# A change to a kernel

A Trainium2 kernel in raw Bass for eight cores. Each change is traced through the code before it is run; then its result is given, and at the end why.

## The inputs

From the reference program:

~~~python
kernel_name = 'mk_recurrent_d1_jaxref_1024_83c431'
def setup_inputs(seed: int = 0):
    np.random.seed(seed)
    _w = jnp.asarray
    def _L0_attn_setup():
        import jax, jax.numpy as jnp
        import numpy as np
        D_MODEL = 1024
        NHEAD = 16
        HEAD_DIM = D_MODEL // NHEAD
        WINDOW = 128
        BATCH = 2
        SEQ = 4096
        def _sliding_window_attention(q, k, v, window):
            B, H, S, D = q.shape
            W = window
            nc = S // W
            qc = q.reshape(B, H, nc, W, D)
            kb = k.reshape(B, H, nc, W, D)
            vb = v.reshape(B, H, nc, W, D)
            kprev = jnp.pad(kb, ((0, 0), (0, 0), (1, 0), (0, 0), (0, 0)))[:, :, :-1]
            vprev = jnp.pad(vb, ((0, 0), (0, 0), (1, 0), (0, 0), (0, 0)))[:, :, :-1]
            k2 = jnp.concatenate([kprev, kb], axis=3)
            v2 = jnp.concatenate([vprev, vb], axis=3)
            scores = jnp.einsum('bhcid,bhcjd->bhcij', qc, k2) / jnp.sqrt(jnp.asarray(D, dtype=q.dtype))
            i = jnp.arange(W)[:, None]
            j = jnp.arange(2 * W)[None, :]
            band = (j >= i + 1) & (j <= i + W)
            c = jnp.arange(nc)[:, None, None]
            valid = band[None] & ((c > 0) | (j[None] >= W))
            neg_inf = jnp.asarray(-jnp.inf, dtype=scores.dtype)
            scores = jnp.where(valid[None, None], scores, neg_inf)
            attn = jax.nn.softmax(scores, axis=-1)
            out = jnp.einsum('bhcij,bhcjd->bhcid', attn, v2)
            return out.reshape(B, H, S, D)
        key = jax.random.key(seed)
        kx, kq, kk, kv, ko = jax.random.split(key, 5)
        scale = 0.02
        return {'x': jax.random.normal(kx, (BATCH, SEQ, D_MODEL), dtype=jnp.float32), 'Wq': jax.random.normal(kq, (D_MODEL, D_MODEL), dtype=jnp.float32) * scale, 'Wk': jax.random.normal(kk, (D_MODEL, D_MODEL), dtype=jnp.float32) * scale, 'Wv': jax.random.normal(kv, (D_MODEL, D_MODEL), dtype=jnp.float32) * scale, 'Wo': jax.random.normal(ko, (D_MODEL, D_MODEL), dtype=jnp.float32) * scale}
    _L0_attn_in = _L0_attn_setup()
    def _L0_ffn_setup():
        import jax, jax.numpy as jnp
        import numpy as np
        INT8_MAX = 127.0
        def _absmax_scale(x, axes):
            amax = jnp.max(jnp.abs(x), axis=axes, keepdims=True)
            return jnp.maximum(amax, 1e-12) / INT8_MAX
        key = jax.random.key(seed)
        k1, k2 = jax.random.split(key)
        lhs = jax.random.normal(k1, (4, 8192, 1024), dtype=jnp.float32)
        rhs = jax.random.normal(k2, (1024, 1024), dtype=jnp.float32)
        return {'lhs': lhs, 'rhs': rhs}
    _L0_ffn_in = _L0_ffn_setup()
    _d = {
        "L0_attn_x": _L0_attn_in["x"],
        "L0_attn_Wq": _L0_attn_in["Wq"],
        "L0_attn_Wk": _L0_attn_in["Wk"],
        "L0_attn_Wv": _L0_attn_in["Wv"],
        "L0_attn_Wo": _L0_attn_in["Wo"],
        "L0_ffn_rhs": _L0_ffn_in["rhs"],
    }
    _x0 = _d["L0_attn_x"]
    _d["L0_attn_x"] = jax.random.normal(jax.random.fold_in(jax.random.key(seed), 1), (16, 2048, 1024), dtype=_x0.dtype)
    del _x0
    return _d
~~~

## The kernel

This version passes the check below. Parts that the changes do not touch are left out, as marked.

~~~python
import numpy as np
import ml_dtypes
import concourse.bass as bass
import concourse.mybir as mybir
from concourse.bass_utils import run_bass_kernel_spmd
from contextlib import ExitStack
F32 = mybir.dt.float32
BF16 = mybir.dt.bfloat16
AF = mybir.ActivationFunctionType
ALU = mybir.AluOpType
AX = mybir.AxisListType
MAGIC = 12582912.0
NC = 32
NSEQ = 16
D = 1024
VW = 16 * 65
XS, XR, QLR, VR, NSM = 4, 3, 6, 6, 6
MEAN, VAR, VE, Y0, YT, RSTD, AMAX, MX, LSH, REC, SQN, BNS = 0, 1, 2, 3, 4, 5, 6, 7, 8, 9, 10, 12
SMW = 24
C_MAGIC, C_NHALF, C_RST, C_RAM, C_RSC, C_RS = 144, 146, 148, 156, 164, 176
NPRE, NTL = 6, 4
class Tokens:
    def __init__(self, named=None):
        self.count = {}
        self.named = named if named is not None else {}
        self.emit = named is not None
    def add(self, sem, n, tag):
        c = self.count.get(sem, 0) + n
        self.count[sem] = c
        if tag is not None:
            self.named[(sem, tag)] = c
def halves(k, *idx):
    return [(k, i, h) for i in idx for h in range(2)]
def slot_gaps(c):
    s = c // 2
    x = [("KQ"[c % 2 == 0], s + 1, g) for g in range(4)]
    v, f, o = halves("V", c + 2), halves("F", c), halves("O", c - 1)
    if c < 2:
        v = halves("V", c + 4)
        return [v[:1], [], v[1:], []]
    if c == 2:
        o0 = halves("O", 0)
        return [x[:2], x[2:] + o0[:1], o0[1:] + o[:1], o[1:] + f]
    if c == 3:
        return [x[:2], x[2:], f[:1], f[1:] + o]
    if c == NC - 2:
        return [f[:1], f[1:], o[:1], o[1:]]
    if c == NC - 1:
        return [f[:1], f[1:], o[:1] + [("TA", c, 0)], o[1:] + [("TA", c, 1)]]
    return [x[:2], x[2:] + v[:1], v[1:] + f[:1], f[1:] + o]
def pe_order():
    one = lambda gs: [("G", [g], range(8)) for g in gs]
    ks = lambda k, s: [(k, s, g) for g in range(4)]
    out = one(halves("TX", 0, 1))
    out += [("G", ks("Q", 0), range(5))] + one(halves("TX", 2)) + [("G", ks("Q", 0), range(5, 7))]
    out += one(halves("TX", 3)) + [("G", ks("Q", 0), range(7, 8))]
    out += one(ks("Q", 1)) + one(halves("TL", 0, 1))
    out += [("G", ks("K", 0), range(8))] + one(halves("TL", 2))
    out += one(ks("K", 1)) + one(halves("TL", 3))
    for h in range(2):
        out += one(halves("TR", *range(4 * h, 4 * h + 4)) + [("RS", 0, h), ("F", 0, h), ("F", 1, h)])
    out += [("G", halves("V", 0, 1), range(8))]
    out += one(halves("TX", 4) + halves("V", 2) + halves("TX", 5) + halves("V", 3))
    for c in range(NC):
        for b, gap in enumerate(slot_gaps(c)):
            out.append(("S", c, b))
            if b:
                out.append(("A", c, b - 1))
            elif c:
                out.append(("A", c - 1, 3))
            out += one(gap)
    last = halves("O", NC - 1)
    out += [("A", NC - 1, 3)] + one([("TA", NC - 1, 2)])
    out += [("G", [g], range(6)) for g in last] + one([("TA", NC - 1, 3)])
    out += [("G", [g], range(6, 8)) for g in last]
    return out
def evacuator(g):
    k, i, h = g
    if k in ("TX", "TL", "TR"):
        return "av"[h == 0]
    return "v" if k in "FO" else "a"
def build():
    nc = bass.Bass("TRN2", target_bir_lowering=False)
    dram = lambda n, shp, dt, k="ExternalInput": nc.dram_tensor(n, shp, dt, kind=k).ap()
    x_h = dram("x", [NC * 128, D], F32)
# ... lines 86 to 89 left out
    y_h = dram("y", [NC * 128, D], F32, "ExternalOutput")
    order = pe_order()
    groups = list(dict.fromkeys(g for o in order if o[0] == "G" for g in o[1]))
    early = [g for g in groups if g[0] in ("TX", "TL", "TR", "RS")]
    bank, before = {}, {}
    for r, gs in enumerate(([g for g in groups if g not in early], early)):
        for i, g in enumerate(gs):
            bank[g] = 4 * r + i % 4
            if i >= 4:
                before[g] = gs[i - 4]
    with ExitStack() as es:
        sb = lambda n, cols, dt: es.enter_context(nc.sbuf_tensor(n, [128, cols], dt))
# ... lines 102 to 109 left out
        qt = [sb(f"qt{i}", 2048, BF16) for i in range(2)]
        kt = [sb(f"kt{i}", 2048, BF16) for i in range(2)]
        vv = [sb(f"vv{i}", VW, BF16) for i in range(VR)]
        ee = [sb(f"ee{i}", 1024, BF16) for i in range(4)]
        ao = [sb(f"ao{i}", 1024, BF16) for i in range(2)]
        aot = [sb(f"aot{i}", 1024, BF16) for i in range(2)]
# ... lines 116 to 122 left out
        sm = sb("sm", 192, F32)
        ps = lambda n, cols: es.enter_context(nc.psum_tensor(n, [128, cols], F32))
        pj = [ps(f"pj{i}", 512) for i in range(4)]
        psc = ps("psc", 1024)
        pav = [ps(f"pav{i}", 512) for i in range(2)]
        banks = [p[:] for p in pj + pav] + [psc[:, 0:512], psc[:, 512:1024]]
# ... lines 129 to 133 left out
        S = {n: es.enter_context(nc.semaphore("s_" + n)) for n in names}
# ... lines 135 to 137 left out
        def op(fn, sem=None, tag=None, n=1):
            if tok[0].emit:
                i = fn()
                if sem is not None:
                    i.then_inc(S[sem], n)
            if sem is not None:
                tok[0].add(sem, n, tag)
        def need(eng, sem, tag):
            if tok[0].emit:
                eng.wait_ge(S[sem], tok[0].named[(sem, tag)])
        def landed(eng, sem, nth):
            if tok[0].emit:
                eng.wait_ge(S[sem], 16 * (nth + 1))
        def own(eng, sem):
            if tok[0].emit:
                eng.wait_ge(S[sem], tok[0].count[sem])
        def col(c, k, n=1):
            b = (c % NSM) * SMW + k
            return sm[:, b:b + n]
        def view(t, off, *dims):
            return bass.AP(t, off, [[t.shape[1], 128]] + [list(d) for d in dims])
        stage = [gg[0], gg[1], zb, tb, xr[0], xr[1], xr[2], tb]
        rst_bf = [aot[0], aot[1], ao[0], ao[1]]
        def emptied(eng, g):
            need(eng, evacuator(g), ("ev",) + g)
        def load_x(sync, c):
            if c >= XS:
                need(sync, "v", ("ql", c - XS))
            op(lambda: sync.dma_start(xs[c % XS][:], x_h[c * 128:(c + 1) * 128, :]), f"lx{c % XS}", c, 16)
        def load_xr(sync, c):
# ... lines 168 to 179 left out
        def t_ql(sync, c):
            need(sync, "v", ("ql", c))
            if c >= QLR:
                need(sync, "t", ("F", c - QLR, 1))
            op(lambda: sync.dma_start_transpose(view(qlt[c % QLR], 0, (128, 8), (1, 128)),
                                                view(qlr[c % 2], 0, (128, 8), (1, 128))), f"tql{c % 2}", c, 16)
        def t_ao(sync, c):
            need(sync, "v", ("norm", c, 3))
            need(sync, "t", ("O", c - 2, 1) if c >= 2 else ("TR", 4 + c, 1))
            op(lambda: sync.dma_start_transpose(view(aot[c % 2], 0, (128, 8), (1, 128)),
                                                view(ao[c % 2], 0, (128, 8), (1, 128))), f"tao{c % 2}", c, 16)
        def store(sync, c):
            need(sync, "p", ("add", c, 1))
            op(lambda: sync.dma_start(y_h[c * 128:(c + 1) * 128, :], xr[c % XR][:]), f"st{c % XR}", c, 16)
        def store_last(sync):
            c = NC - 1
            for h, sem in enumerate((f"st{c % XR}", "stl")):
                need(sync, "pv"[h], ("add", c, h))
                op(lambda h=h: sync.dma_start(y_h[c * 128:(c + 1) * 128, h * 512:(h + 1) * 512],
                                              xr[c % XR][:, h * 512:(h + 1) * 512]), sem, c, 16)
        def load_rh(sync, i):
            if i == 7:
                need(sync, "p", ("rcast", 3))
            op(lambda: sync.dma_start(stage[i][:], rhst_h[i * 128:(i + 1) * 128, :]), f"rh{i % 7}", i, 16)
        def emit_sync(sync):
            for c in range(4):
                load_x(sync, c)
            landed(sync, "wk5", 0)
            for i in range(8):
                load_rh(sync, i)
            for c in range(4, 7):
                load_x(sync, c)
            for c in range(NC):
                if c:
                    t_ao(sync, c - 1)
                if 2 <= c < NC - 5:
                    load_x(sync, c + 5)
                if c:
                    load_xr(sync, c - 1)
                if c >= 2:
                    store(sync, c - 2)
                if 2 <= c < NC - 4:
                    t_xn(sync, c + 4)
                if c < NC - 4:
                    t_ql(sync, c + 4)
            load_xr(sync, NC - 1)
            store(sync, NC - 2)
            store_last(sync)
            for i in range(XR):
                landed(sync, f"st{i}", (NC - 1 - i) // XR)
            landed(sync, "stl", 0)
        def bn(v, c):
            landed(v, f"lx{c % XS}", c // XS)
            for h in range(2):
                op(lambda h=h: v.bn_stats(col(c, BNS + 6 * h, 6), xs[c % XS][:, h * 512:(h + 1) * 512]), "v")
            own(v, "v")
            op(lambda: v.bn_aggr(col(c, MEAN, 2), col(c, BNS, 12)), "v", ("bn", c))
        def ev_t(eng, g):
# ... lines 238 to 249 left out
            n = 256 if k == "TA" else 512
            src = banks[bank[g]][:, 0:n // 2].bitcast(BF16).rearrange("p (k t) -> p k t", t=128)
            if evacuator(g) == "v":
                op(lambda: eng.tensor_copy(dst, src), "v", ("ev",) + g)
            else:
                op(lambda: eng.copy(dst, src), "a", ("ev",) + g)
        def xn(v, c):
            need(v, "p", ("rstd", c))
            if 2 <= c < NPRE + 2:
                need(v, "t", ("TX", c - 2, 1))
            elif c >= 2:
                landed(v, f"txn{c % 2}", (c - 2 - NPRE) // 2)
            op(lambda: v.tensor_scalar(xnr[c % 2][:], xs[c % XS][:], col(c, MEAN), col(c, RSTD),
                                       ALU.subtract, ALU.mult), "v", ("xn", c))
        def amax(v, c):
            need(v, "a", ("cen", c))
            op(lambda: v.reduce_max(col(c, AMAX), xs[c % XS][:], AX.X, apply_absolute_value=True), "v")
            need(v, "p", ("rstd", c))
            own(v, "v")
            op(lambda: v.tensor_scalar(col(c, MX), col(c, AMAX), col(c, RSTD), 1e-12, ALU.mult, ALU.max), "v")
            own(v, "v")
            op(lambda: v.reciprocal(col(c, REC), col(c, MX)), "v")
            op(lambda: v.tensor_scalar_mul(col(c, LSH), col(c, MX), 0.5 / 127.0), "v", ("lsh", c))
            own(v, "v")
            op(lambda: v.tensor_scalar(col(c, SQN), col(c, REC), -127.0, col(c, RSTD), ALU.mult, ALU.mult),
               "v", ("sq", c))
        def ql(v, c):
            need(v, "a", ("qp", c))
            if 2 <= c < NTL + 2:
                need(v, "t", ("TL", c - 2, 1))
            elif c >= 2:
                landed(v, f"tql{c % 2}", (c - 2 - NTL) // 2)
            op(lambda: v.tensor_scalar(qlr[c % 2][:], xs[c % XS][:], -MAGIC, None, ALU.add), "v", ("ql", c))
# ... lines 283 to 294 left out
        def norm(v, c, b):
# ... lines 296 to 303 left out
            op(lambda: v.tensor_tensor(view(ao[c % 2], b * 256, (64, 4), (1, 64)), view(p, 0, (66, 4), (1, 64)),
                                       bass.AP(sm, C_RS + 4 * (b % 2), [[192, 128], [1, 4], [0, 64]]), ALU.mult),
               "v", ("norm", c, b))
        def zev(v, c, h):
            need(v, "t", ("F", c, h))
            if c == 0:
                emptied(v, ("RS", 0, h))
                need(v, "p", ("rcast", 3))
            else:
                need(v, "v", ("g", c - 1, h))
            op(lambda: v.scalar_tensor_tensor(zz[h], banks[bank["F", c, h]], col(c, LSH),
                                              rsb[:, h * 512:(h + 1) * 512], ALU.mult, ALU.mult),
               "v", ("ev", "F", c, h))
        def gate(v, c, h):
            need(v, "a", ("tanh", c, h))
            g = gg[c % 2][:, h * 512:(h + 1) * 512]
            op(lambda: v.scalar_tensor_tensor(g, g, 1.0, zz[h], ALU.add, ALU.mult), "v", ("g", c, h))
        def t1(v, c, h):
            need(v, "t", ("O", c, h))
            need(v, "v", ("g", c, h))
            need(v, "p", ("add", c - 1, h) if c else ("rcast", 7))
            op(lambda: v.tensor_tensor(tt[h], banks[bank["O", c, h]], gg[c % 2][:, h * 512:(h + 1) * 512],
                                       ALU.mult), "v", ("ev", "O", c, h))
        def add_last(v):
# ... lines 328 to 331 left out
            op(lambda: v.tensor_tensor(r, tt[1], r, ALU.add), "v", ("add", c, 1))
        def rabs(v, i):
            landed(v, f"rh{i % 7}", i // 7)
            op(lambda: v.reduce_max(sm[:, C_RAM + i:C_RAM + i + 1], stage[i][:], AX.X,
                                    apply_absolute_value=True), "v")
        def rscale(v, i):
            ram, rsc, rst = [sm[:, o + i:o + i + 2] for o in (C_RAM, C_RSC, C_RST)]
            own(v, "v")
            op(lambda: v.tensor_scalar(ram, ram, 1e-12, None, ALU.max), "v")
            own(v, "v")
            op(lambda: v.reciprocal(rsc, ram), "v")
            op(lambda: v.tensor_scalar_mul(rst, ram, 1.0 / 127.0), "v")
            own(v, "v")
            op(lambda: v.tensor_scalar_mul(rsc, rsc, 127.0), "v", ("rsc", i))
        def rdiag(v, h):
            need(v, "v", ("rsc", 4 * h + 2))
            if h == 0:
                landed(v, "li", 0)
            op(lambda: v.tensor_tensor(view(rsb, h * 512, (128, 4), (1, 128)), view(ident, 0, (0, 4), (1, 128)),
                                       bass.AP(sm, C_RST + 4 * h, [[192, 128], [1, 4], [0, 128]]), ALU.mult),
               "v", ("rdiag", h))
        def evac_v(v, g):
            k, i, h = g
            if k == "F":
                zev(v, i, h)
            elif k == "O":
                t1(v, i, h)
            elif evacuator(g) == "v":
                ev_t(v, g)
        def emit_vector(v):
            op(lambda: v.memset(sm[:, C_MAGIC:C_MAGIC + 1], MAGIC), "v")
            op(lambda: v.memset(sm[:, C_NHALF:C_NHALF + 1], -0.5), "v", ("const", 0))
            op(lambda: v.memset(ones[:], 1.0), "v", ("const", 1))
            for i in range(VR):
                op(lambda i=i: v.memset(view(vv[i], 64, (65, 16)), 1.0), "v", ("ones", i))
            bn(v, 0)
            bn(v, 1)
            xn(v, 0)
            xn(v, 1)
            evac_v(v, ("TX", 0, 0))
            evac_v(v, ("TX", 1, 0))
            bn(v, 2)
            bn(v, 3)
            xn(v, 2)
            xn(v, 3)
            amax(v, 0)
            evac_v(v, ("TX", 2, 0))
            evac_v(v, ("TX", 3, 0))
            ql(v, 0)
            amax(v, 1)
            ql(v, 1)
            amax(v, 2)
            evac_v(v, ("TL", 0, 0))
            ql(v, 2)
            amax(v, 3)
            evac_v(v, ("TL", 1, 0))
            ql(v, 3)
            evac_v(v, ("TL", 2, 0))
            rabs(v, 0)
            rabs(v, 1)
            rscale(v, 0)
            evac_v(v, ("TL", 3, 0))
            rabs(v, 2)
            rabs(v, 3)
            rscale(v, 2)
            rdiag(v, 0)
            evac_v(v, ("TR", 0, 0))
            evac_v(v, ("TR", 1, 0))
            rabs(v, 4)
            evac_v(v, ("TR", 2, 0))
            rabs(v, 5)
            rscale(v, 4)
            evac_v(v, ("TR", 3, 0))
            rabs(v, 6)
            zev(v, 0, 0)
            rabs(v, 7)
            rscale(v, 6)
            rdiag(v, 1)
            gate(v, 0, 0)
            zev(v, 1, 0)
            evac_v(v, ("TR", 4, 0))
            evac_v(v, ("TR", 5, 0))
            gate(v, 1, 0)
            evac_v(v, ("TR", 6, 0))
            evac_v(v, ("TR", 7, 0))
            bn(v, 4)
            zev(v, 0, 1)
            xn(v, 4)
            gate(v, 0, 1)
            zev(v, 1, 1)
            bn(v, 5)
            xn(v, 5)
            gate(v, 1, 1)
            evac_v(v, ("TX", 4, 0))
            evac_v(v, ("TX", 5, 0))
            extra = {(0, 1): [(amax, 4)], (0, 3): [(ql, 4)], (1, 1): [(amax, 5)], (1, 3): [(ql, 5)]}
            held, gates = None, []
            for c in range(NC):
                ln = 2 <= c < NC - 4
                for b, gap in enumerate(slot_gaps(c)):
                    if held:
                        evac_v(v, held)
                        if held[0] == "F":
                            gates.append(held[1:])
# ... lines 436 to 464 left out
            add_last(v)
        def cen(a, c):
            need(a, "v", ("bn", c))
            need(a, "v", ("xn", c))
            op(lambda: a.activation(xs[c % XS][:], xs[c % XS][:], AF.Identity, scale=-1.0, bias=col(c, MEAN)),
               "a", ("cen", c))
        def qp(a, c):
            need(a, "v", ("sq", c))
            op(lambda: a.activation(xs[c % XS][:], xs[c % XS][:], AF.Copy, scale=col(c, SQN), bias=MAGIC),
               "a", ("qp", c))
        def rq(a, i):
            need(a, "v", ("rsc", i - i % 2))
            st = stage[i]
            op(lambda: a.activation(st[:], st[:], AF.Copy, scale=sm[:, C_RSC + i:C_RSC + i + 1], bias=MAGIC),
               "a", ("rq", i))
        def ev_qk(a, k, s, g):
            need(a, "t", (k, s, g))
            dst = (qt if k == "Q" else kt)[s % 2]
            op(lambda: a.copy(dst[:, g * 512:(g + 1) * 512], banks[bank[k, s, g]]), "a", ("ev", k, s, g))
        def ev_v(a, c, h):
            need(a, "t", ("V", c, h))
            if h == 0 and c < VR:
                need(a, "v", ("ones", c))
            op(lambda: a.copy(view(vv[c % VR], h * 8 * 65, (65, 8), (1, 64)),
                              view(pj[bank["V", c, h]], 0, (64, 8), (1, 64))), "a", ("ev", "V", c, h))
        def ex(a, c, b):
            need(a, "t", ("S", c, b))
            if c:
                need(a, "t", ("A", c - 1, b))
            if c % NSEQ:
                o, i = ee[b][:], psc[:]
            else:
                o, i = view(ee[b], 128, (256, 4), (1, 128)), view(psc, 128, (256, 4), (1, 128))
            op(lambda: a.activation(o, i, AF.Exp, scale=0.125), "a", ("exp", c, b))
        def th(a, c, h):
            need(a, "v", ("ev", "F", c, h))
            if c >= 2:
                need(a, "v", ("ev", "O", c - 2, h))
            op(lambda: a.activation(gg[c % 2][:, h * 512:(h + 1) * 512], zz[h][:], AF.Tanh), "a", ("tanh", c, h))
        def evac_a(a, g):
            k, i, h = g
            if k in ("Q", "K"):
                ev_qk(a, *g)
            elif k == "V":
                ev_v(a, i, h)
            elif k == "RS":
                need(a, "t", g)
                op(lambda: a.copy(rsb[:, h * 512:(h + 1) * 512], banks[bank[g]]), "a", ("ev",) + g)
            elif evacuator(g) == "a":
                ev_t(a, g)
        def emit_scalar(a):
# ... lines 516 to 518 left out
            need(a, "v", ("const", 0))
            evac_a(a, ("TX", 0, 1))
            cen(a, 0)
            evac_a(a, ("TX", 1, 1))
            cen(a, 1)
            cen(a, 2)
            qp(a, 0)
            cen(a, 3)
            evac_a(a, ("TX", 2, 1))
            qp(a, 1)
            evac_a(a, ("TX", 3, 1))
            for g in range(4):
                ev_qk(a, "Q", 0, g)
            qp(a, 2)
            for g in range(4):
                ev_qk(a, "Q", 1, g)
            evac_a(a, ("TL", 0, 1))
            qp(a, 3)
            evac_a(a, ("TL", 1, 1))
            for g in range(4):
                ev_qk(a, "K", 0, g)
            evac_a(a, ("TL", 2, 1))
            for g in range(4):
                ev_qk(a, "K", 1, g)
            rq(a, 0)
            rq(a, 1)
            evac_a(a, ("TL", 3, 1))
            rq(a, 2)
            rq(a, 3)
            for i in range(3):
                evac_a(a, ("TR", i, 1))
            rq(a, 4)
            evac_a(a, ("TR", 3, 1))
            evac_a(a, ("RS", 0, 0))
            rq(a, 5)
            th(a, 0, 0)
            rq(a, 6)
            rq(a, 7)
            th(a, 1, 0)
            for i in range(4, 8):
                evac_a(a, ("TR", i, 1))
            evac_a(a, ("RS", 0, 1))
            th(a, 0, 1)
            cen(a, 4)
            th(a, 1, 1)
            cen(a, 5)
            for g in halves("V", 0, 1) + [("TX", 4, 1)] + halves("V", 2) + [("TX", 5, 1)]:
                evac_a(a, g)
            for g in halves("V", 3):
                evac_a(a, g)
            extra = {(0, 2): 4, (1, 2): 5}
            tanhs = []
            for c in range(NC):
                ln = 2 <= c < NC - 4
                for b, gap in enumerate(slot_gaps(c)):
                    ex(a, c, b)
                    for g in tanhs:
                        th(a, *g)
                    if ln and b == 1:
                        cen(a, c + 4)
                    if ln and b == 2:
                        qp(a, c + 4)
                    if (c, b) in extra:
                        qp(a, extra[c, b])
                    for g in gap:
                        evac_a(a, g)
                    tanhs = [g[1:] for g in gap if g[0] == "F"]
            for b in (2, 3):
                evac_a(a, ("TA", NC - 1, b))
        def group_steps(t, g):
            k, i, j = g
            p = banks[bank[g]]
            if k == "RS":
                yield [lambda: t.matmul(p, ones[:], rsb[:, j * 512:(j + 1) * 512], start=True, stop=True)]
            elif k[0] == "T":
                src = {"TX": xnr, "TL": qlr, "TA": ao}.get(k)
                src, n = (src[i % 2], 4 if k != "TA" else 2) if src else (rst_bf[i % 4], 4)
                o = p[:, 0:n * 64].bitcast(BF16)
                yield [(lambda m=m: t.transpose(o[:, m * 128:(m + 1) * 128],
                                                src[:, (j * n + m) * 128:(j * n + m + 1) * 128], ident[:]))
                       for m in range(n)]
            elif k in "QK":
                w = wq if k == "Q" else wk
                for kc in range(8):
                    yield [(lambda kc=kc, m=m: t.matmul(
                        p[:, m * 256:(m + 1) * 256],
                        w[:, kc * 1024 + (2 * j + m) * 128:kc * 1024 + (2 * j + m + 1) * 128],
                        xnt[i % 2][:, kc * 256:(kc + 1) * 256],
                        start=(kc == 0 and m == 0), stop=(kc == 7), skip_group_check=True)) for m in range(2)]
            else:
                src, off, step, w = {"V": (xnt[(i // 2) % 2], (i % 2) * 128, 256, wv), "F": (qlt[i % QLR], 0, 128, qrhs),
                                     "O": (aot[i % 2], 0, 128, wo)}[k]
                for kc in range(8):
                    yield [lambda kc=kc: t.matmul(p[:], src[:, off + kc * step:off + kc * step + 128],
                                                  w[:, kc * 1024 + j * 512:kc * 1024 + (j + 1) * 512],
                                                  start=(kc == 0), stop=(kc == 7))]
        def pe_ready(t, g):
            k, i, j = g
            if g in before:
                emptied(t, before[g])
            if k == "TX" and j == 0:
                if i == 0:
                    landed(t, "li", 0)
                need(t, "v", ("xn", i))
            if k == "TL" and j == 0:
                need(t, "v", ("ql", i))
            if k == "TR" and j == 0:
                need(t, "p", ("rcast", i))
            if k == "RS":
                need(t, "v", ("rdiag", j))
            if k == "TA":
                need(t, "v", ("norm", i, j))
            chunks = [2 * i, 2 * i + 1] if k in "QK" else [i] if k == "V" else []
            for c in chunks if j == 0 else []:
                if c < NPRE:
                    for h in range(2):
                        emptied(t, ("TX", c, h))
                else:
                    landed(t, f"txn{c % 2}", (c - NPRE) // 2)
            if k == "F":
                if j == 0 and i >= NTL:
                    landed(t, f"tql{i % 2}", (i - NTL) // 2)
                for h in range(2):
                    if j == 0 and i < NTL:
                        emptied(t, ("TL", i, h))
                    if i == 0:
                        emptied(t, ("TR", 4 * j + 3, h))
            if k == "O" and j == 0:
                if i == NC - 1:
                    emptied(t, ("TA", i, 2))
                else:
                    landed(t, f"tao{i % 2}", i // 2)
                if i == 0:
                    for kc in range(8):
                        landed(t, f"wo{kc}", 0)
        def pe_groups(t, gs, ks):
            for g in gs:
                if ks[0] == 0:
                    pe_ready(t, g)
                elif g == ("O", NC - 1, 0):
                    emptied(t, ("TA", NC - 1, 3))
            steps = [list(group_steps(t, g)) for g in gs]
            first = gs[0] in (("Q", 0, 0), ("K", 0, 0), ("V", 0, 0))
            for kc in ks:
                if first:
                    landed(t, f"w{gs[0][0].lower()}{kc}", 0)
                for g, st in zip(gs, steps):
                    if kc >= len(st):
                        continue
                    for n, f in enumerate(st[kc]):
                        last = kc == len(st) - 1 and n == len(st[kc]) - 1
                        op(f, "t" if last else None, g)
        def pe_scores(t, c, b):
            if b:
                need(t, "a", ("exp", c, b - 1))
            elif c:
                need(t, "a", ("exp", c - 1, 3))
            else:
                for g in early[-4:]:
                    emptied(t, g)
            if b == 0 and c % 2 == 0:
                for k in "QK":
                    need(t, "a", ("ev", k, c // 2, 3))
            s, o = c // 2, (c % 2) * 128
            todo = []
            for m in (2 * b, 2 * b + 1):
                for part in range(2):
                    if part == 0 and c % NSEQ == 0:
                        continue
                    kk, ko = (kt[s % 2], o) if part else ((kt[s % 2], 0) if c % 2 else (kt[(s + 1) % 2], 128))
# ... lines 689 to 696 left out
        def pe_av(t, c, b):
            need(t, "v", ("mask", c, b))
            if b >= 2:
                need(t, "v", ("norm", c, b - 2))
            elif c:
                need(t, "v", ("norm", c - 1, b + 2))
            if b == 0:
                need(t, "a", ("ev", "V", c, 1))
            e, p = ee[b], pav[b % 2]
            todo = []
            for n in range(4):
                h = 4 * b + n
                e0 = (h % 2) * 512 + (n // 2) * 256
                vc = vv[c % VR][:, h * 65:h * 65 + 65]
                vp = vv[(c - 1) % VR][:, h * 65:h * 65 + 65]
                out = p[:, n * 66:n * 66 + 65]
                both = c % NSEQ != 0
                if both:
                    todo.append(lambda out=out, e0=e0, vp=vp: t.matmul(out, e[:, e0:e0 + 128], vp,
                                                                      start=True, stop=False))
                todo.append(lambda out=out, e0=e0, vc=vc, both=both: t.matmul(
                    out, e[:, e0 + 128:e0 + 256], vc, start=not both, stop=True))
            for n, f in enumerate(todo):
                op(f, "t" if n == len(todo) - 1 else None, ("A", c, b))
        def emit_tensor(t):
            for o in order:
                if o[0] == "G":
                    pe_groups(t, o[1], o[2])
                elif o[0] == "S":
                    pe_scores(t, o[1], o[2])
                else:
                    pe_av(t, o[1], o[2])
        def rstd(p, c):
            need(p, "v", ("bn", c))
            if c == 0:
                need(p, "v", ("const", 0))
            nh = sm[:, C_NHALF:C_NHALF + 1]
            op(lambda: p.tensor_scalar(col(c, VE), col(c, VAR), 1e-5, 1.0, ALU.add, ALU.mult), "p")
            own(p, "p")
            op(lambda: p.tensor_tensor(col(c, Y0), col(c, VE), nh, ALU.pow), "p")
            own(p, "p")
            op(lambda: p.tensor_tensor(col(c, YT), col(c, Y0), col(c, VE), ALU.mult), "p")
            own(p, "p")
            op(lambda: p.tensor_tensor(col(c, YT), col(c, YT), col(c, Y0), ALU.mult), "p")
            own(p, "p")
            op(lambda: p.tensor_scalar(col(c, YT), col(c, YT), -0.5, 1.5, ALU.mult, ALU.add), "p")
            own(p, "p")
            op(lambda: p.tensor_tensor(col(c, RSTD), col(c, YT), col(c, Y0), ALU.mult), "p", ("rstd", c))
        def add(p, c, h):
            need(p, "v", ("ev", "O", c, h))
            if h == 0:
                landed(p, f"lr{c % XR}", c // XR)
            r = xr[c % XR][:, h * 512:(h + 1) * 512]
            op(lambda: p.tensor_tensor(r, tt[h], r, ALU.add), "p", ("add", c, h))
        def rcast(p, i):
            need(p, "a", ("rq", i))
            if i >= 4:
                need(p, "t", ("TR", i - 4, 1))
            op(lambda: p.tensor_scalar(rst_bf[i % 4][:], stage[i][:], -MAGIC, 1.0, ALU.add, ALU.mult),
               "p", ("rcast", i))
        def load_w(p, w, rows):
            t, src = (wq, wk, wv, wo)[w], w_hs[w]
            for kc in rows:
                op(lambda kc=kc: p.dma_start(t[:, kc * 1024:(kc + 1) * 1024], src[kc * 128:(kc + 1) * 128, :]),
                   f"w{'qkvo'[w]}{kc}", 0, 16)
        def emit_gpsimd(p):
            load_w(p, 0, range(4))
            rstd(p, 0)
            rstd(p, 1)
            load_w(p, 0, range(4, 8))
            load_w(p, 1, range(3))
            rstd(p, 2)
            rstd(p, 3)
            load_w(p, 1, range(3, 8))
            rcast(p, 0)
            rcast(p, 1)
            load_w(p, 2, range(4))
            rcast(p, 2)
            rcast(p, 3)
            load_w(p, 2, range(4, 8))
            for i in range(4, 8):
                rcast(p, i)
            rstd(p, 4)
            rstd(p, 5)
            load_w(p, 3, range(8))
            held = None
            for c in range(2, NC):
                for b, gap in enumerate(slot_gaps(c)):
                    todo = [held] if held else []
                    held = None
                    for g in gap:
                        if g[0] == "O":
                            todo.append(g)
                    if b == 3 and gap[-1] == todo[-1]:
                        held = todo.pop()
                    if b == 0 and c < NC - 4:
                        for g in todo:
                            add(p, *g[1:])
                        rstd(p, c + 4)
                        todo = []
                    for g in todo:
                        add(p, *g[1:])
            if held:
                add(p, *held[1:])
            add(p, NC - 1, 0)
# ... lines 802 to 806 left out
        def _(sync):
            emit_sync(sync)
        @block.vector
        def _(vector):
            emit_vector(vector)
        @block.scalar
        def _(scalar):
            emit_scalar(scalar)
        @block.tensor
        def _(tensor):
            emit_tensor(tensor)
        @block.gpsimd
        def _(gpsimd):
            emit_gpsimd(gpsimd)
    return nc
_NC_CACHE = [None]
# ... lines 823 to 841 left out
~~~

## The check

Each version is built for the chip and then run in the instruction-level simulator with its race detector on. The run must end, and the outputs must be finite and agree with the reference within bounds. A version can fail by a data race, a semaphore race, a deadlock, NaN or inf, wrong values, a read of memory that it has not written, or a refusal by the build. The simulator fills memory that was never written with NaN and refuses most reads of bytes that still belong to an earlier tile. The race detector takes semaphore waits and drains, with what follows from them, as order. Queue order serves between TensorE's matmuls and transposes, except in the row-tile case below; on another engine it does not order a compute instruction's write after an earlier compute instruction's read, whatever the distance. It also counts as data races, when nothing orders them, two engines on one PSUM bank and 32-partition quadrant, reads included; two matmuls from different row tiles of one tiling mode into one bank and quadrant; and two Pool instructions in which different Q7 cores both read or both write the same 16 partitions, the cores being counted from each operand's start partition. A wait on an engine's compute instruction covers its earlier compute instructions. Most reads of SBUF or PSUM bytes last written under another tensor's name are refused, padding included.

## Change 1, to the kernel above

~~~diff
--- before.py
+++ after.py
@@ -35,9 +35,11 @@
     s = c // 2
     x = [("KQ"[c % 2 == 0], s + 1, g) for g in range(4)]
     v, f, o = halves("V", c + 2), halves("F", c), halves("O", c - 1)
-    if c < 2:
-        v = halves("V", c + 4)
-        return [v[:1], [], v[1:], []]
+    if c == 0:
+        return [halves("TX", 4, 5), halves("V", 4)[:1], halves("V", 4)[1:], []]
+    if c == 1:
+        v, f1 = halves("V", 5), [("F", i, 1) for i in range(2)]
+        return [halves("TR", 4, 5), v[:1] + halves("TR", 6, 7), v[1:] + [("RS", 0, 1)] + f1[:1], f1[1:]]
     if c == 2:
         o0 = halves("O", 0)
         return [x[:2], x[2:] + o0[:1], o0[1:] + o[:1], o[1:] + f]
@@ -51,16 +53,16 @@
 def pe_order():
     one = lambda gs: [("G", [g], range(8)) for g in gs]
     ks = lambda k, s: [(k, s, g) for g in range(4)]
-    out = one(halves("TX", 0, 1))
-    out += [("G", ks("Q", 0), range(5))] + one(halves("TX", 2)) + [("G", ks("Q", 0), range(5, 7))]
-    out += one(halves("TX", 3)) + [("G", ks("Q", 0), range(7, 8))]
-    out += one(ks("Q", 1)) + one(halves("TL", 0, 1))
-    out += [("G", ks("K", 0), range(8))] + one(halves("TL", 2))
-    out += one(ks("K", 1)) + one(halves("TL", 3))
-    for h in range(2):
-        out += one(halves("TR", *range(4 * h, 4 * h + 4)) + [("RS", 0, h), ("F", 0, h), ("F", 1, h)])
-    out += [("G", halves("V", 0, 1), range(8))]
-    out += one(halves("TX", 4) + halves("V", 2) + halves("TX", 5) + halves("V", 3))
+    q0, q1, k0, k1 = ks("Q", 0), ks("Q", 1), ks("K", 0), ks("K", 1)
+    v0, v1 = halves("V", 0, 1), halves("V", 2, 3)
+    each = lambda gs, steps: [("G", [g], steps) for g in gs]
+    out = one(halves("TX", 0, 1)) + [("G", q0, range(4))] + one(halves("TX", 2)) + [("G", q0, range(4, 5))]
+    out += one(halves("TX", 3)) + [("G", q1, range(5)), ("G", q0, range(5, 6)), ("G", q1, range(5, 6))]
+    out += each(q0 + q1, range(6, 8))
+    out += [("G", k0, range(4)), ("G", k1, range(4))] + each(k0 + k1, range(4, 8))
+    out += one(halves("TL", 0, 1))
+    out += [("G", v0, range(4)), ("G", v1, range(4))] + each(v0 + v1, range(4, 8))
+    out += one(halves("TL", 2, 3) + halves("TR", 0, 1, 2, 3) + [("RS", 0, 0), ("F", 0, 0), ("F", 1, 0)])
     for c in range(NC):
         for b, gap in enumerate(slot_gaps(c)):
             out.append(("S", c, b))
@@ -78,6 +80,8 @@
     k, i, h = g
     if k in ("TX", "TL", "TR"):
         return "av"[h == 0]
+    if k in ("Q", "K"):
+        return "av"[i == 1]
     return "v" if k in "FO" else "a"
 def build():
     nc = bass.Bass("TRN2", target_bir_lowering=False)
@@ -90,7 +94,8 @@
     y_h = dram("y", [NC * 128, D], F32, "ExternalOutput")
     order = pe_order()
     groups = list(dict.fromkeys(g for o in order if o[0] == "G" for g in o[1]))
-    early = [g for g in groups if g[0] in ("TX", "TL", "TR", "RS")]
+    early = halves("TX", 2, 3) + [("Q", 1, g) for g in range(4)] + [("K", 1, g) for g in range(4)]
+    early += halves("V", 2, 3) + halves("TL", 2, 3) + halves("TR", 0, 1, 2, 3) + [("RS", 0, 0)]
     bank, before = {}, {}
     for r, gs in enumerate(([g for g in groups if g not in early], early)):
         for i, g in enumerate(gs):
@@ -157,7 +162,7 @@
         def view(t, off, *dims):
             return bass.AP(t, off, [[t.shape[1], 128]] + [list(d) for d in dims])
         stage = [gg[0], gg[1], zb, tb, xr[0], xr[1], xr[2], tb]
-        rst_bf = [aot[0], aot[1], ao[0], ao[1]]
+        rst_bf = [aot[0], aot[1], ao[0], ao[1]] + aot * 2
         def emptied(eng, g):
             need(eng, evacuator(g), ("ev",) + g)
         def load_x(sync, c):
@@ -185,7 +190,7 @@
                                                 view(qlr[c % 2], 0, (128, 8), (1, 128))), f"tql{c % 2}", c, 16)
         def t_ao(sync, c):
             need(sync, "v", ("norm", c, 3))
-            need(sync, "t", ("O", c - 2, 1) if c >= 2 else ("TR", 4 + c, 1))
+            need(sync, "t", ("O", c - 2, 1) if c >= 2 else ("TR", 6 + c, 1))
             op(lambda: sync.dma_start_transpose(view(aot[c % 2], 0, (128, 8), (1, 128)),
                                                 view(ao[c % 2], 0, (128, 8), (1, 128))), f"tao{c % 2}", c, 16)
         def store(sync, c):
@@ -204,11 +209,16 @@
         def emit_sync(sync):
             for c in range(4):
                 load_x(sync, c)
-            landed(sync, "wk5", 0)
-            for i in range(8):
+            landed(sync, "wk4", 0)
+            for i in range(4):
                 load_rh(sync, i)
-            for c in range(4, 7):
-                load_x(sync, c)
+            landed(sync, "wv2", 0)
+            load_x(sync, 4)
+            load_x(sync, 5)
+            landed(sync, "wv6", 0)
+            for i in range(4, 8):
+                load_rh(sync, i)
+            load_x(sync, 6)
             for c in range(NC):
                 if c:
                     t_ao(sync, c - 1)
@@ -254,7 +264,7 @@
             else:
                 op(lambda: eng.copy(dst, src), "a", ("ev",) + g)
         def xn(v, c):
-            need(v, "p", ("rstd", c))
+            need(v, "p", ("rstd", c if c >= NPRE else c - c % 2))
             if 2 <= c < NPRE + 2:
                 need(v, "t", ("TX", c - 2, 1))
             elif c >= 2:
@@ -264,7 +274,7 @@
         def amax(v, c):
             need(v, "a", ("cen", c))
             op(lambda: v.reduce_max(col(c, AMAX), xs[c % XS][:], AX.X, apply_absolute_value=True), "v")
-            need(v, "p", ("rstd", c))
+            need(v, "p", ("rstd", c if c >= NPRE else c - c % 2))
             own(v, "v")
             op(lambda: v.tensor_scalar(col(c, MX), col(c, AMAX), col(c, RSTD), 1e-12, ALU.mult, ALU.max), "v")
             own(v, "v")
@@ -352,7 +362,11 @@
                "v", ("rdiag", h))
         def evac_v(v, g):
             k, i, h = g
-            if k == "F":
+            if k in ("Q", "K"):
+                need(v, "t", g)
+                dst = (qt if k == "Q" else kt)[i % 2]
+                op(lambda: v.tensor_copy(dst[:, h * 512:(h + 1) * 512], banks[bank[g]]), "v", ("ev",) + g)
+            elif k == "F":
                 zev(v, i, h)
             elif k == "O":
                 t1(v, i, h)
@@ -366,65 +380,57 @@
                 op(lambda i=i: v.memset(view(vv[i], 64, (65, 16)), 1.0), "v", ("ones", i))
             bn(v, 0)
             bn(v, 1)
+            bn(v, 2)
             xn(v, 0)
             xn(v, 1)
             evac_v(v, ("TX", 0, 0))
+            bn(v, 3)
             evac_v(v, ("TX", 1, 0))
-            bn(v, 2)
-            bn(v, 3)
+            amax(v, 0)
             xn(v, 2)
             xn(v, 3)
-            amax(v, 0)
             evac_v(v, ("TX", 2, 0))
-            evac_v(v, ("TX", 3, 0))
             ql(v, 0)
             amax(v, 1)
+            evac_v(v, ("TX", 3, 0))
             ql(v, 1)
             amax(v, 2)
-            evac_v(v, ("TL", 0, 0))
-            ql(v, 2)
             amax(v, 3)
-            evac_v(v, ("TL", 1, 0))
-            ql(v, 3)
-            evac_v(v, ("TL", 2, 0))
+            for g in range(4):
+                evac_v(v, ("Q", 1, g))
             rabs(v, 0)
             rabs(v, 1)
             rscale(v, 0)
-            evac_v(v, ("TL", 3, 0))
+            evac_v(v, ("K", 1, 0))
+            evac_v(v, ("K", 1, 1))
             rabs(v, 2)
+            evac_v(v, ("K", 1, 2))
+            evac_v(v, ("K", 1, 3))
+            evac_v(v, ("TL", 0, 0))
+            evac_v(v, ("TL", 1, 0))
+            ql(v, 2)
+            ql(v, 3)
             rabs(v, 3)
             rscale(v, 2)
             rdiag(v, 0)
-            evac_v(v, ("TR", 0, 0))
-            evac_v(v, ("TR", 1, 0))
+            bn(v, 4)
+            bn(v, 5)
+            evac_v(v, ("TL", 2, 0))
+            evac_v(v, ("TL", 3, 0))
+            for i in range(4):
+                evac_v(v, ("TR", i, 0))
+            xn(v, 4)
+            xn(v, 5)
             rabs(v, 4)
-            evac_v(v, ("TR", 2, 0))
+            zev(v, 0, 0)
             rabs(v, 5)
             rscale(v, 4)
-            evac_v(v, ("TR", 3, 0))
-            rabs(v, 6)
-            zev(v, 0, 0)
-            rabs(v, 7)
-            rscale(v, 6)
-            rdiag(v, 1)
             gate(v, 0, 0)
             zev(v, 1, 0)
-            evac_v(v, ("TR", 4, 0))
-            evac_v(v, ("TR", 5, 0))
+            rabs(v, 6)
             gate(v, 1, 0)
-            evac_v(v, ("TR", 6, 0))
-            evac_v(v, ("TR", 7, 0))
-            bn(v, 4)
-            zev(v, 0, 1)
-            xn(v, 4)
-            gate(v, 0, 1)
-            zev(v, 1, 1)
-            bn(v, 5)
-            xn(v, 5)
-            gate(v, 1, 1)
-            evac_v(v, ("TX", 4, 0))
-            evac_v(v, ("TX", 5, 0))
-            extra = {(0, 1): [(amax, 4)], (0, 3): [(ql, 4)], (1, 1): [(amax, 5)], (1, 3): [(ql, 5)]}
+            extra = {(0, 1): [(rabs, 7), (rscale, 6)], (0, 2): [(rdiag, 1)], (0, 3): [(amax, 4)], (1, 1): [(ql, 4)],
+                     (1, 2): [(amax, 5)], (2, 0): [(ql, 5)]}
             held, gates = None, []
             for c in range(NC):
                 ln = 2 <= c < NC - 4
@@ -486,7 +492,7 @@
             if h == 0 and c < VR:
                 need(a, "v", ("ones", c))
             op(lambda: a.copy(view(vv[c % VR], h * 8 * 65, (65, 8), (1, 64)),
-                              view(pj[bank["V", c, h]], 0, (64, 8), (1, 64))), "a", ("ev", "V", c, h))
+                              banks[bank["V", c, h]].rearrange("p (n d) -> p n d", d=64)), "a", ("ev", "V", c, h))
         def ex(a, c, b):
             need(a, "t", ("S", c, b))
             if c:
@@ -521,52 +527,35 @@
             cen(a, 0)
             evac_a(a, ("TX", 1, 1))
             cen(a, 1)
+            qp(a, 0)
+            evac_a(a, ("TX", 2, 1))
             cen(a, 2)
-            qp(a, 0)
+            evac_a(a, ("TX", 3, 1))
             cen(a, 3)
-            evac_a(a, ("TX", 2, 1))
             qp(a, 1)
-            evac_a(a, ("TX", 3, 1))
             for g in range(4):
                 ev_qk(a, "Q", 0, g)
             qp(a, 2)
-            for g in range(4):
-                ev_qk(a, "Q", 1, g)
-            evac_a(a, ("TL", 0, 1))
             qp(a, 3)
-            evac_a(a, ("TL", 1, 1))
             for g in range(4):
                 ev_qk(a, "K", 0, g)
-            evac_a(a, ("TL", 2, 1))
-            for g in range(4):
-                ev_qk(a, "K", 1, g)
             rq(a, 0)
             rq(a, 1)
-            evac_a(a, ("TL", 3, 1))
+            evac_a(a, ("TL", 0, 1))
+            evac_a(a, ("TL", 1, 1))
             rq(a, 2)
             rq(a, 3)
-            for i in range(3):
-                evac_a(a, ("TR", i, 1))
+            for g in halves("V", 0, 1, 2, 3):
+                evac_a(a, g)
+            for g in halves("TL", 2, 3) + halves("TR", 0, 1, 2, 3) + [("RS", 0, 0)]:
+                evac_a(a, g)
+            cen(a, 4)
+            cen(a, 5)
             rq(a, 4)
-            evac_a(a, ("TR", 3, 1))
-            evac_a(a, ("RS", 0, 0))
+            th(a, 0, 0)
             rq(a, 5)
-            th(a, 0, 0)
-            rq(a, 6)
-            rq(a, 7)
             th(a, 1, 0)
-            for i in range(4, 8):
-                evac_a(a, ("TR", i, 1))
-            evac_a(a, ("RS", 0, 1))
-            th(a, 0, 1)
-            cen(a, 4)
-            th(a, 1, 1)
-            cen(a, 5)
-            for g in halves("V", 0, 1) + [("TX", 4, 1)] + halves("V", 2) + [("TX", 5, 1)]:
-                evac_a(a, g)
-            for g in halves("V", 3):
-                evac_a(a, g)
-            extra = {(0, 2): 4, (1, 2): 5}
+            extra = {(0, 1): [(rq, 6)], (0, 2): [(rq, 7)], (1, 0): [(qp, 4)], (1, 3): [(qp, 5)]}
             tanhs = []
             for c in range(NC):
                 ln = 2 <= c < NC - 4
@@ -578,8 +567,8 @@
                         cen(a, c + 4)
                     if ln and b == 2:
                         qp(a, c + 4)
-                    if (c, b) in extra:
-                        qp(a, extra[c, b])
+                    for f, i in extra.get((c, b), []):
+                        f(a, i)
                     for g in gap:
                         evac_a(a, g)
                     tanhs = [g[1:] for g in gap if g[0] == "F"]
@@ -592,7 +581,7 @@
                 yield [lambda: t.matmul(p, ones[:], rsb[:, j * 512:(j + 1) * 512], start=True, stop=True)]
             elif k[0] == "T":
                 src = {"TX": xnr, "TL": qlr, "TA": ao}.get(k)
-                src, n = (src[i % 2], 4 if k != "TA" else 2) if src else (rst_bf[i % 4], 4)
+                src, n = (src[i % 2], 4 if k != "TA" else 2) if src else (rst_bf[i], 4)
                 o = p[:, 0:n * 64].bitcast(BF16)
                 yield [(lambda m=m: t.transpose(o[:, m * 128:(m + 1) * 128],
                                                 src[:, (j * n + m) * 128:(j * n + m + 1) * 128], ident[:]))
@@ -652,19 +641,19 @@
                     for kc in range(8):
                         landed(t, f"wo{kc}", 0)
         def pe_groups(t, gs, ks):
-            for g in gs:
-                if ks[0] == 0:
-                    pe_ready(t, g)
-                elif g == ("O", NC - 1, 0):
-                    emptied(t, ("TA", NC - 1, 3))
+            w = gs[0][0].lower()
+            arriving = gs[0][1] < (4 if w == "v" else 2) and w in "qkv"
             steps = [list(group_steps(t, g)) for g in gs]
-            first = gs[0] in (("Q", 0, 0), ("K", 0, 0), ("V", 0, 0))
             for kc in ks:
-                if first:
-                    landed(t, f"w{gs[0][0].lower()}{kc}", 0)
+                if arriving:
+                    landed(t, f"w{w}{kc}", 0)
                 for g, st in zip(gs, steps):
                     if kc >= len(st):
                         continue
+                    if kc == 0:
+                        pe_ready(t, g)
+                    elif kc == 6 and g == ("O", NC - 1, 0):
+                        emptied(t, ("TA", NC - 1, 3))
                     for n, f in enumerate(st[kc]):
                         last = kc == len(st) - 1 and n == len(st[kc]) - 1
                         op(f, "t" if last else None, g)
@@ -678,7 +667,7 @@
                     emptied(t, g)
             if b == 0 and c % 2 == 0:
                 for k in "QK":
-                    need(t, "a", ("ev", k, c // 2, 3))
+                    emptied(t, (k, c // 2, 3))
             s, o = c // 2, (c % 2) * 128
             todo = []
             for m in (2 * b, 2 * b + 1):
@@ -727,21 +716,23 @@
                 else:
                     pe_av(t, o[1], o[2])
         def rstd(p, c):
-            need(p, "v", ("bn", c))
+            n = 2 if c < NPRE else 1
+            need(p, "v", ("bn", c + n - 1))
             if c == 0:
                 need(p, "v", ("const", 0))
-            nh = sm[:, C_NHALF:C_NHALF + 1]
-            op(lambda: p.tensor_scalar(col(c, VE), col(c, VAR), 1e-5, 1.0, ALU.add, ALU.mult), "p")
+            f = lambda k: bass.AP(sm, (c % NSM) * SMW + k, [[192, 128], [SMW, n]])
+            nh = bass.AP(sm, C_NHALF, [[192, 128], [0, n]])
+            op(lambda: p.tensor_scalar(f(VE), f(VAR), 1e-5, 1.0, ALU.add, ALU.mult), "p")
             own(p, "p")
-            op(lambda: p.tensor_tensor(col(c, Y0), col(c, VE), nh, ALU.pow), "p")
+            op(lambda: p.tensor_tensor(f(Y0), f(VE), nh, ALU.pow), "p")
             own(p, "p")
-            op(lambda: p.tensor_tensor(col(c, YT), col(c, Y0), col(c, VE), ALU.mult), "p")
+            op(lambda: p.tensor_tensor(f(YT), f(Y0), f(VE), ALU.mult), "p")
             own(p, "p")
-            op(lambda: p.tensor_tensor(col(c, YT), col(c, YT), col(c, Y0), ALU.mult), "p")
+            op(lambda: p.tensor_tensor(f(YT), f(YT), f(Y0), ALU.mult), "p")
             own(p, "p")
-            op(lambda: p.tensor_scalar(col(c, YT), col(c, YT), -0.5, 1.5, ALU.mult, ALU.add), "p")
+            op(lambda: p.tensor_scalar(f(YT), f(YT), -0.5, 1.5, ALU.mult, ALU.add), "p")
             own(p, "p")
-            op(lambda: p.tensor_tensor(col(c, RSTD), col(c, YT), col(c, Y0), ALU.mult), "p", ("rstd", c))
+            op(lambda: p.tensor_tensor(f(RSTD), f(YT), f(Y0), ALU.mult), "p", ("rstd", c))
         def add(p, c, h):
             need(p, "v", ("ev", "O", c, h))
             if h == 0:
@@ -751,8 +742,8 @@
         def rcast(p, i):
             need(p, "a", ("rq", i))
             if i >= 4:
-                need(p, "t", ("TR", i - 4, 1))
-            op(lambda: p.tensor_scalar(rst_bf[i % 4][:], stage[i][:], -MAGIC, 1.0, ALU.add, ALU.mult),
+                need(p, "t", ("TR", i - (4 if i < 6 else 2), 1))
+            op(lambda: p.tensor_scalar(rst_bf[i][:], stage[i][:], -MAGIC, 1.0, ALU.add, ALU.mult),
                "p", ("rcast", i))
         def load_w(p, w, rows):
             t, src = (wq, wk, wv, wo)[w], w_hs[w]
@@ -760,25 +751,25 @@
                 op(lambda kc=kc: p.dma_start(t[:, kc * 1024:(kc + 1) * 1024], src[kc * 128:(kc + 1) * 128, :]),
                    f"w{'qkvo'[w]}{kc}", 0, 16)
         def emit_gpsimd(p):
-            load_w(p, 0, range(4))
+            load_w(p, 0, range(2))
+            need(p, "v", ("bn", 0))
+            load_w(p, 0, range(2, 4))
             rstd(p, 0)
-            rstd(p, 1)
             load_w(p, 0, range(4, 8))
-            load_w(p, 1, range(3))
             rstd(p, 2)
-            rstd(p, 3)
-            load_w(p, 1, range(3, 8))
+            load_w(p, 1, range(8))
+            landed(p, "rh1", 0)
+            load_w(p, 2, range(4))
             rcast(p, 0)
             rcast(p, 1)
-            load_w(p, 2, range(4))
+            load_w(p, 2, range(4, 8))
             rcast(p, 2)
             rcast(p, 3)
-            load_w(p, 2, range(4, 8))
+            rstd(p, 4)
+            landed(p, "rh6", 0)
+            load_w(p, 3, range(8))
             for i in range(4, 8):
                 rcast(p, i)
-            rstd(p, 4)
-            rstd(p, 5)
-            load_w(p, 3, range(8))
             held = None
             for c in range(2, NC):
                 for b, gap in enumerate(slot_gaps(c)):
~~~

### Trace

1. The hunks, in order.
- `slot_gaps`: c=0 now holds TX 4,5 and V4. c=1 holds TR 4–7, V5, RS(0,1), F(0,1), F(1,1).
- `pe_order`: the prologue interleaves Q0/Q1, K0/K1 and V0–3, and ends at F(1,0).
- `evacuator`: Q/K of s=1 go to "v".
- `early`: an explicit list on banks 4–7.
- `rst_bf` has 8 entries. rcast 6,7 reuse aot, and `t_ao` waits TR 6+c.
- `emit_sync`: loads gated on wk4, wv2, wv6.
- `xn`, `amax`, `rstd`: statistics in pairs for c<6.
- `emit_vector`, `emit_scalar`: reordered, with new `extra` tables.
- `ev_v` reads `banks[...]`. `pe_groups` calls `pe_ready` at kc==0. `pe_scores` uses `emptied`.
- `rcast` and `emit_gpsimd`: new waits on rh1, rh6 and bn 0.

2. Does `early` match issue order, which `before[g] = gs[i - 4]` needs? It lists TX2,3 (4), Q1 (4), K1 (4), V2,3 (4), TL2,3 (4), TR0–3 (8), RS(0,0), 29 in all. The tensor queue first issues them in that order. Banks are 4+i%4: Q1 g0 takes bank 4 after TX(2,0) is emptied, V(2,0) after K1 g0, TL(2,0) after V(2,0). `early[-4:]` is TR(2,1), TR(3,0), TR(3,1), RS(0,0), indices 25–28, covering all four banks. S(0,0) therefore waits for psc and pav to be empty.

3. The other ring: TX0,1 are 0–3, Q0 4–7, K0 8–11, TL0,1 12–15, V0,1 16–19, F(0,0) 20, F(1,0) 21, TX4,5 22–25, V4 26–27, TR4,5 28–31, V(5,0) 32, TR6,7 33–36, V(5,1) 37, RS(0,1) 38, F(0,1) 39, F(1,1) 40, then Q2 41–44. TX(5,0) reuses bank 0 after zev(0,0), TX(5,1) bank 1 after zev(1,0); both precede the vector loop. Q2 g3 (44) waits for F(1,1), and Q2 g2 for F(0,1).

4. Are split groups started and awaited correctly? q0 runs kc 0–3, 4, 5, 6–7; q1 0–4, 5, 6–7; k and v 0–3, 4–7. Each kc appears once. `if kc == 0: pe_ready(t, g)` runs before each group's first matmul, and interleaved groups sit in different banks, so no start clears another's bits. `arriving` waits `w{w}{kc}` for Q/K s<2 and V c<4; later groups follow those waits. O(31,0) keeps its wait at kc==6. No gap here.

5. V2,3 now lie in pav and psc banks, where the old `view(pj[...])` would have indexed out of range. `.rearrange("p (n d) -> p n d", d=64)` gives [128,8,64], the shape of the destination. ScalarE may read PSUM, so this is legal.

6. Q1/K1 on vector: evac_v waits `need(v, "t", g)` and copies PSUM to qt[1]/kt[1]. `emptied(t, (k, c // 2, 3))` resolves to "v" for s=1, and one wait covers g0–2. Q3 later overwrites on scalar after matmuls that follow S(3,·), and K3 after matmuls that follow S(4,·).

7. Is aot reused too early? rcast 4 and 5 wait TR(0,1), TR(1,1); rcast 6 and 7 wait `("TR", i - 2, 1)`, TR4 and TR5. TR i reads `rst_bf[i]`. t_ao(0) waits TR(6,1) and t_ao(1) TR(7,1), the last readers of aot0 and aot1. ao0 and ao1 are last read by TR2, TR3, before any score group, and norm consumes A output issued later on the tensor queue. The body of norm is left out.

8. Paired rstd: `[[192, 128], [SMW, n]]` from slot c. c=4 with VE reaches columns 98 and 122; all within 192. The wait on bn c+1 covers both VARs. nh is a zero-step read of the memset constant, awaited at c=0. RSTD for odd chunks is awaited under the even tag by xn and amax. Pool touches only SBUF. `own(p, "p")` separates the dependent steps.

9. Prologue cycle? rstd(2) needs bn(3), which follows the TX(0,0) evacuation, which needs xn(0), rstd(0), bn(1): no loop. Scalar qp(0) before TX(2,1) needs amax(0), which needs cen(0) only. rq(0) needs rsc 0, issued after Q1 evacuation, which needs wq only. wv 4–7 wait rcast 1, hence rq 1, hence rscale(0), and sync's load_rh(0..1) needs only wk4. rscale(2) comes after TL0,1 and ql 2,3; TL0,1 precede V on the tensor queue, so scalar rq 2,3 before V evacuation are reachable.

10. Second half: load_x 4,5 wait wv2, ql 0, ql 1. rstd(4) needs bn(5), which follows rdiag(0). load_rh 4–6 wait wv6. load_rh(7) waits rcast 3. rh6 is issued before that wait, so Pool's `landed(p, "rh6", 0)` ends. Scalar rq(4) needs rscale(4), after zev(0,0); th(0,0) follows, then gate(0,0) and zev(1,0). rcast 6 needs TR(4,1) at slot (1,0) and rq 6 at (0,1); TR6 is at (1,1). Consistent.

11. Semaphore thresholds: rh0 serves loads 0 and 7. load 7 is behind rcast 3, thus behind rabs(0)'s wait at 16. rh1, rh6, wk4, wv2, wv6 have one increment each. Unambiguous.

12. Staging buffers overwritten? zev(0,h) waits rcast 3, covering gg0, gg1 and zb before tanh and zz write them. t1(0) waits rcast 7 for tb. load_xr is partly left out; its guards were not edited.

13. Deferred F(0,1), F(1,1): F(0,1) waits `("TR", 7, h)` evacuations, zev(0,1) waits RS(0,1), and RS(0,1) waits rdiag(1) at (0,2). zev(1,1) needs gate(0,1) earlier in the vector stream. F(0,1) ends gap (1,2); F(1,1) ends gap (1,3), held to (2,0). Scalar issues th(0,1) after ex(1,3). Where `gates` drains is left out; one slot lies between, and no printed line shows a reversal.

14. Slot-0 LSH is read by zev(0,1) and rewritten by amax(6), whose `own(v, "v")` orders it. t_ql(6) waits F(0,1), issued in c=1. t_ql(4) waits ql 4 at (1,1), t_ql(5) ql 5 at (2,0); t_ao(0) between them feeds O(0) at (2,1). qp 4 at (1,0) follows amax(4) at (0,3), and qp 5 at (1,3) follows amax(5) at (1,2). No cycle appears.

15. Weighing: no printed line yields a race, a bad bank or a cycle. The riskiest new access is rcast 6,7 into aot with t_ao behind it, closed by `("TR", i - (4 if i < 6 else 2), 1)` and `("TR", 6 + c, 1)`. The residual risk is the unseen gate drain, which would show as a deadlock. The forecast is a pass.

Verdict before the run: it passes the check (chance of passing: 82 in 100).

### Result

The version passed the check. It also gave the right result on a Trainium2 chip.

## Why change 1 passed

A near version failed with a data race:

~~~text
RaceCondition: Single-core race (core 0)
WRITE(ao0) without proper synchronization with prior op WRITE(ao0) which is Pool instruction #61, but this WRITE is only synchronized with Pool instructions through #50.
Prior Instruction I-10812 :  PL TensorScalarPtr out=[dt.bfloat16@ao0_set:[[1024, 128], [1, 1024]]] in=[dt.float32@xr2_set:[[1024, 128], [1, 1024]], -12582912, 1] op0=AluOpType.add reverse0=False op1=AluOpType.mult reverse1=False apply_transpose=False is_tensor_scalar_addr=False is_scalar_tensor_tensor=False is_tensor_tensor_scan=False negate_second_output=False  update:S[s_p]++1
[cut]
~~~

From that version to this one:

~~~diff
--- before.py
+++ after.py
@@ -163,5 +163,5 @@
             return bass.AP(t, off, [[t.shape[1], 128]] + [list(d) for d in dims])
         stage = [gg[0], gg[1], zb, tb, xr[0], xr[1], xr[2], tb]
-        rst_bf = [aot[0], aot[1], ao[0], ao[1]]
+        rst_bf = [aot[0], aot[1], ao[0], ao[1]] + aot * 2
         def emptied(eng, g):
             need(eng, evacuator(g), ("ev",) + g)
@@ -191,5 +191,5 @@
         def t_ao(sync, c):
             need(sync, "v", ("norm", c, 3))
-            need(sync, "t", ("O", c - 2, 1) if c >= 2 else ("TR", 4 + c, 1))
+            need(sync, "t", ("O", c - 2, 1) if c >= 2 else ("TR", 6 + c, 1))
             op(lambda: sync.dma_start_transpose(view(aot[c % 2], 0, (128, 8), (1, 128)),
                                                 view(ao[c % 2], 0, (128, 8), (1, 128))), f"tao{c % 2}", c, 16)
@@ -582,5 +582,5 @@
             elif k[0] == "T":
                 src = {"TX": xnr, "TL": qlr, "TA": ao}.get(k)
-                src, n = (src[i % 2], 4 if k != "TA" else 2) if src else (rst_bf[i % 4], 4)
+                src, n = (src[i % 2], 4 if k != "TA" else 2) if src else (rst_bf[i], 4)
                 o = p[:, 0:n * 64].bitcast(BF16)
                 yield [(lambda m=m: t.transpose(o[:, m * 128:(m + 1) * 128],
@@ -743,6 +743,6 @@
             need(p, "a", ("rq", i))
             if i >= 4:
-                need(p, "t", ("TR", i - 4, 1))
-            op(lambda: p.tensor_scalar(rst_bf[i % 4][:], stage[i][:], -MAGIC, 1.0, ALU.add, ALU.mult),
+                need(p, "t", ("TR", i - (4 if i < 6 else 2), 1))
+            op(lambda: p.tensor_scalar(rst_bf[i][:], stage[i][:], -MAGIC, 1.0, ALU.add, ALU.mult),
                "p", ("rcast", i))
         def load_w(p, w, rows):
~~~

The place most easily broken is where the last cast weight blocks sit once TR 4–7 move from the prologue into c == 1. In the near version `rst_bf[i % 4]` put rcast 6 in `ao[0]`, read from `stage[6]`, which is `xr[2]`. That is the message's prior Pool write, `ao0` from `xr2`. The unprinted later writer is likely `norm` of chunk 0, which writes `ao[c % 2]`. The near rcast 6 waited for TR(2,1), and its consumer TR 6 is issued in gap (1,1), after A(0,3), so nothing led from rcast 6 to that norm.

In the kernel before the change the same lines were safe. TR 6 came before S(0,0) on the tensor queue and waited for rcast 6, and norm waited behind that queue.

Here `[aot[0], aot[1], ao[0], ao[1]] + aot * 2` sends rcast 6 and 7 to aot. `("TR", i - (4 if i < 6 else 2), 1)` holds them for TR 4 and 5, `rst_bf[i]` makes the transposes read the same buffers, and `("TR", 6 + c, 1)` holds `t_ao` for TR 6 and 7. The deciding rule is the stated check: two engines' writes to the same bytes need a semaphore path between them.

The trace in hindsight. The forecast was right. Step 7 decided it: rcast 6 and 7 go to aot, `t_ao` waits for TR 6 and 7, and ao is free before the scores.

Step 9 is false twice. "amax(0), which needs cen(0) only": `amax` also waits for `("rstd", 0)`. "Q1 evacuation, which needs wq only": `pe_ready` for Q1 also waits for the TX evacuations of chunks 2 and 3. Neither adds a cycle.

Steps 12 and 13 lean on left-out lines: the names behind `zz` and `tt`, and where groups are held and gates drain. The pass settles the doubt about the gate drain in the simulator; the chip run also gave the right result.

To carry over. When consumers of a rotating staging buffer are moved later, check each buffer borrowed from another stage: the new owner's first write must still follow the last staged write and its read through a wait, as PE queue position gave here before the move.
